# A change to a kernel

A Trainium2 kernel in raw Bass. Each change is traced through the code before it is run; then its result is given, and at the end why.

## The inputs

From the reference program:

~~~python
kernel_name = 'mk_gps_d1_gnn_r8_a39a78'
~~~

The reference program's inputs, by name, type and shape:

~~~text
x: float32 [6250, 256]
src: int32 [100000]
dst: int32 [100000]
L0_gnn_W: float32 [256, 256]
L0_gnn_conv_bias: float32 [256]
L0_gnn_ln_weight: float32 [256]
L0_gnn_ln_bias: float32 [256]
L0_gnn_prelu_a: float32 [1]
L0_mix_t: float32 [4]
L0_mix_w_qkv: float32 [256, 384]
L0_mix_mem_kv: float32 [2, 4, 32, 4]
L0_mix_w_out: float32 [128, 256]
L0_mix_b_out: float32 [256]
L0_mix_g_out: float32 [256]
L0_mix_g_pre: float32 [256]
L0_ffn_gamma: float32 [256]
L0_ffn_beta: float32 [256]
L0_ffn_Wr: float32 [256, 8]
L0_ffn_br: float32 [8]
L0_ffn_W1: float32 [8, 256, 512]
L0_ffn_b1: float32 [8, 512]
L0_ffn_W2: float32 [8, 512, 256]
L0_ffn_b2: float32 [8, 256]
~~~

## The kernel

This version passes the check below. Parts that the changes do not touch are left out, as marked.

~~~python
import concourse.bass as bass
from concourse import mybir
from contextlib import ExitStack
f32, i32, bf16, f16 = mybir.dt.float32, mybir.dt.int32, mybir.dt.bfloat16, mybir.dt.float16
i16 = mybir.dt.int16
ALU, ACT, AX = mybir.AluOpType, mybir.ActivationFunctionType, mybir.AxisListType
P = 128
N, E, D = 6250, 100000, 256
NX, HID, EPS = 8, 512, 1e-5
HEADS, DH, MEM = 4, 32, 4
KC = D // P
HC = HID // P
T = -(-N // P)
TAIL = N - (T - 1) * P
NP = T * P
GC = 4
GE = GC * P
NG = -(-E // GE)
GH = NG // 2
WIN = 96
# ... lines 21 to 26 stand in the diff
DW = 8
DLIM = P - DW
MD = ND * GC
GQ = NG - ND
FIRST = (1 - GQ) % 4
ZR = 6
WC = 2
NWC = -(-T // WC)
ACCW = N + P
assert ACCW >= (N // WIN + 1) * WIN and ND < GH and NG == 2 * GH and NG == 4 * T and NC % (2 * OHC) == 0 and T % 4 == 1
# ... lines 37 to 40 left out
assert (NTILE - 1) % 4 == 0
IB = 7
NB = 7
assert 2 * T == 2 * NB * IB
ZS = 16
UN = 4
U = T // UN
W1ROW = KC * HID + HC
def build(nc, a_x, a_src, a_dst, a_gw, a_cb, a_lnw, a_lnb, a_pre, a_wqkv, a_mk, a_mv, a_wout, a_bout,
          a_gout, a_gpre, a_gamma, a_beta, a_wr, a_br, a_w1, a_w2, a_b2, a_out):
# ... lines 51 to 53 left out
    with ExitStack() as ctx:
        def sb(name, shape, dt=f32):
            return ctx.enter_context(nc.sbuf_tensor(name, shape, dt))
        def semaphore(phase, name):
            phase.append(nc.alloc_semaphore(name))
            return phase[-1]
# ... lines 60 to 63 left out
        R2 = sb("R2", [P, KC * NP])
        R3 = sb("R3", [P, KC * ACCW])
        RG = sb("RG", [P, 4 * W1ROW])
        x_all = R1[:, 0:T * D].rearrange("p (t f) -> p t f", f=D)
        zT = R2[:, :].rearrange("p (k n) -> p k n", k=KC)
        y_all = x_all
        o_all = x_all
        adj = [R1[:, b * T * P:(b + 1) * T * P].rearrange("p (j n) -> p j n", n=P) for b in range(2)]
        def o_tile(t):
            return zT[:, :, bass.ds(t * P, P)]
# ... lines 74 to 76 left out
        grows = RG[:, 0:16 * D].rearrange("p (s f) -> p s f", f=D)
        dstrel = sb("dstrel", [P, NG + 1, GC])
        dslow = R1[:, 0:NC].rearrange("p (g c) -> p g c", c=GC)
        gw = RG[:, 4 * D:6 * D].rearrange("p (k n) -> p k n", k=KC)
        cbias, lnw, lnb = (RG[:, k * D:(k + 1) * D] for k in (6, 7, 8))
        stats = RG[:, 9 * D:9 * D + 6 * T].rearrange("p (t s) -> p t s", s=6)
        mv = RG[:, 9 * D + 6 * T:9 * D + 8 * T].rearrange("p (t s) -> p t s", s=2)
# ... lines 84 to 99 left out
        valid = sb("valid", [P, 1])
        negbig = sb("negbig", [P, 1])
        wqkv = sb("wqkv", [P, KC, 384])
        gpre = sb("gpre", [P, KC])
        gamma = sb("gamma", [P, KC])
        beta = sb("beta", [P, KC])
        wr = sb("wr", [P, KC, NX])
        wout = sb("wout", [P, D])
        cw = wout
        bout = sb("bout", [P, D])
        gout = sb("gout", [P, D])
        pre = sb("pre", [P, 1])
        brr = sb("brr", [P, NX])
        mk = sb("mk", [P, MEM])
        mvv = sb("mvv", [P, MEM])
        deg = sb("deg", [P, T])
        dinv = sb("dinv", [P, T])
        rstd = sb("rstd", [P, T])
        zs_s = sb("zs_s", [P, T])
        zs_b = sb("zs_b", [P, T])
        cq = sb("cq", [P, T])
        x1s = sb("x1s", [P, T])
        x1b = sb("x1b", [P, T])
        ssq = sb("ssq", [P, T])
        sa = sb("sa", [P, T])
        sc = sb("sc", [P, T])
        sd = sb("sd", [P, T])
        slot = sb("slot", [P, 4, D])
# ... lines 128 to 140 left out
            def done(self, ins):
                self.n = self.n + 1
                ins.then_inc(self.s, 1)
                self.eng.wait_ge(self.s, self.n)
# ... lines 145 to 149 left out
        tmpf = R3[:, 5120:6144].rearrange("p (h e) -> p h e", h=2)
        dT = R3[:, 6144:6144 + NC].rearrange("p (g c) -> p g c", c=GC)
        dTi = R3[:, 7000:7000 + NC].bitcast(i32)
        hiI = R3[:, 7800:7800 + NC].bitcast(i32)
        loI = R3[:, 8600:8600 + NC].bitcast(i32)
# ... lines 155 to 164 stand in the diff
        root3, val3, tmp3 = (RG[:, 3560 + 3 * T * k:3560 + 3 * T * (k + 1)] for k in range(3))
        negmean, total_x = sd[:, :], sa[:, :]
        iwin_i = slotb[:, 1, 0:P].bitcast(i32)
        cols = sb("cols", [P, 16])
# ... lines 169 to 173 left out
        TWICE = 2 * FULL - E
        assert 0 <= TWICE < GE
        phase = []
        with nc.Block() as block:
# ... lines 178 to 183 stand in the diff
            dv = semaphore(phase, "p_dve_order")
            pl = semaphore(phase, "p_pool_order")
            rel_ok = semaphore(phase, "p_rel_ready")
            tr_ok = semaphore(phase, "p_transposed")
# ... lines 188 to 191 left out
            oh_ok = semaphore(phase, "p_onehots_ready")
            oh_free = semaphore(phase, "p_onehots_free")
            deg_ok = semaphore(phase, "p_deg_ready")
            slow_ok = semaphore(phase, "p_outside_ready")
            slow_out = semaphore(phase, "p_outside_stored")
            root_in = semaphore(phase, "p_root_in")
            root_ok = semaphore(phase, "p_root_done")
            aff_ok = semaphore(phase, "p_affine_ready")
            z_ok = semaphore(phase, "p_z_ready")
            sum_ok = semaphore(phase, "p_sums")
# ... lines 202 to 205 left out
            def _(sp):
                for src_, dst_, sem_ in ((a_dst, dst_ld, d_in), (a_src, src_ld, e_in)):
                    for h, at in enumerate((0, E - FULL)):
                        sp.dma_start(dst_[0:GH, h, :], src_[at:at + FULL].rearrange("(p e) -> p e", e=GE)).then_inc(sem_, 16)
                sp.wait_ge(pads, 1)
                for k in range(7):
                    lo, hi = 7 * k, min(7 * k + 7, T - 1)
# ... lines 213 to 218 stand in the diff
                    sp.wait_ge(z_ok, q * 4 + 4)
                    sp.dma_start(table[bass.ds(q * (4 * P), 4 * P), :].rearrange("(t p) f -> p t f", p=P),
                                 zslot[:, 4 * h:4 * h + 4, :]).then_inc(tw[h], 16)
                with nc.sync.Fori(0, T // ZS) as i:
                    for h in range(4):
                        write(i * 4 + h, h)
                sp.wait_ge(z_ok, T)
                sp.dma_start(table[(T - 1) * P:N, :], zslot[0:TAIL, 0, :]).then_inc(tw[0], 16)
                for h in range(4):
# ... lines 228 to 269 stand in the diff
                    for u in range(UN):
# ... lines 271 to 277 stand in the diff
                        act.wait_ge(tw[h], turn * 16)
                        act.wait_ge(zt_ps, q * 4 - 12)
                    for u in range(4):
                        act.activation(zslot[:, 4 * h + u, :],
                                       x_all[:, bass.ds(q * 4 + u, 1), :].rearrange("p a f -> p (a f)"),
                                       ACT.Identity, bias=zs_b[:, bass.ds(q * 4 + u, 1)],
                                       scale=zs_s[:, bass.ds(q * 4 + u, 1)]).then_inc(z_ok, 1)
                for h in range(4):
                    z_tiles(h, h, 0)
                with nc.scalar.Fori(1, T // ZS) as i:
# ... lines 288 to 291 left out
                act.activation(zslot[:, 0, :], x_all[:, T - 1, :], ACT.Identity, bias=zs_b[:, T - 1:T],
                               scale=zs_s[:, T - 1:T]).then_inc(z_ok, 1)
            @block.gpsimd
            def _(pool):
                n = 0
                def step(ins):
                    nonlocal n
                    n += 1
                    ins.then_inc(pl, 1)
                    pool.wait_ge(pl, n)
                step(nc.gpsimd.memset(ident[:, :], 0.0))
                step(nc.gpsimd.affine_select(out=ident[:, :], in_=ident[:, :], compare_op=ALU.not_equal, fill=1.0,
                                             base=0, pattern=[[-1, P]], channel_multiplier=1))
                pool.sem_inc(const, 1)
                step(nc.gpsimd.iota(iox[:, :, :], pattern=[[1, P], [0, OHC]], base=0, channel_multiplier=0,
                                    allow_small_or_imprecise_dtypes=True))
                step(nc.gpsimd.iota(iwin_i, pattern=[[1, P]], base=0, channel_multiplier=0))
                step(nc.gpsimd.tensor_copy(iwin[:, :], iwin_i))
                pool.sem_inc(const, 1)
                step(nc.gpsimd.memset(ones[:, :], 1.0))
                step(nc.gpsimd.affine_select(out=tri[:, :], in_=ones[:, :], compare_op=ALU.is_gt, fill=0.0,
                                             base=0, pattern=[[1, P]], channel_multiplier=-1))
                step(nc.gpsimd.affine_select(out=valid[:, :], in_=ones[:, 0:1], compare_op=ALU.is_gt, fill=0.0,
                                             base=TAIL, pattern=[[0, 1]], channel_multiplier=-1))
                step(nc.gpsimd.memset(inblk, 0.0))
                for a, b in DBLK:
                    step(nc.gpsimd.tensor_copy(inblk[:, a:b], ident[:, a:a + 1].to_broadcast([P, b - a])))
                step(nc.gpsimd.affine_select(out=isd[:, 0:1], in_=ones[:, 0:1], compare_op=ALU.is_gt, fill=0.0,
                                             base=ND, pattern=[[0, 1]], channel_multiplier=-1))
                step(nc.gpsimd.affine_select(out=isd[:, 1:2], in_=ones[:, 0:1], compare_op=ALU.is_ge, fill=float(WIN // DW),
                                             base=-ND, pattern=[[0, 1]], channel_multiplier=1))
                pool.sem_inc(const, 1)
# ... lines 324 to 330 stand in the diff
                    pool.wait_ge(zt_ok, t + 5)
                    nc.gpsimd.tensor_copy(acc[:, :, bass.ds(t * P, P)], zT[:, :, bass.ds(t * P, P)]).then_inc(pl, 1)
                with nc.gpsimd.Fori(0, U) as i:
                    for u in range(0, UN, 2):
                        own_rows(i * UN + u)
                pool.wait_ge(zt_ok, T + 4)
                nc.gpsimd.tensor_copy(acc[:, :, (T - 1) * P:N], zT[:, :, (T - 1) * P:N]).then_inc(pl, 1)
# ... lines 338 to 344 stand in the diff
                    if n == 1:
                        pe.wait_ge(const, 3)
                        pe.wait_ge(least_ok, 1)
                        nc.tensor.matmul(ps[6][0:GH, 500:501], inblk[0:GH, 0:GH], least[0:GH, 0:1], start=True,
# ... lines 349 to 358 left out
                pe.wait_ge(tr_ev, 1)
                for k in range(GC + 1):
                    last = nc.tensor.transpose(ps[0][0:1, k * GH:(k + 1) * GH], cols[0:GH, 4 + k:5 + k],
                                               ident[0:GH, 0:GH])
# ... lines 363 to 371 stand in the diff
                        last.then_inc(oh_free, 1)
                nc.tensor.matmul(ps[7][:, 0:T], zeroB, zeroB[:, 0:T], start=False, stop=True).then_inc(deg_ok, 1)
                def flip(t, u):
                    pe.wait_ge(z_ok, t + 1)
# ... lines 376 to 380 left out
                with nc.tensor.Fori(0, T // ZS) as i:
# ... lines 382 to 385 left out
            def _(v):
                nc.vector.memset(x_all[:, T - 1, :], 0.0).then_inc(pads, 1)
                nc.vector.memset(dstrel[:, NG, :], -1.0)
                nc.vector.memset(zeroB, 0.0).then_inc(oh_ok, 1)
                ch = Chain(v, dv)
                v.wait_ge(d_in, 16 * 2)
                h = slice(0, GH)
# ... lines 393 to 404 left out
                ch.done(nc.vector.tensor_scalar(cut[h, :], cols[h, 4:8], float(DLIM), None, ALU.is_gt))
# ... lines 406 to 415 left out
                v.wait_ge(e_in, 16 * 2)
                ch.done(nc.vector.tensor_copy(srcf[h, :, :], src_ld[h, :, :]))
                v.sem_inc(rel_ok, 1)
                ch.done(nc.vector.tensor_scalar(tmpf[h, :, :], dstf[h, :, :], float(N), None, ALU.is_lt))
# ... lines 420 to 428 left out
                ch.done(nc.vector.tensor_copy(hiB, hiI))
                ch.done(nc.vector.tensor_copy(loB, loI))
                v.wait_ge(tr_ev, 4)
                nc.vector.tensor_scalar(slowT[:, 0:ND, :], dstrel[:, 0:ND, :], float(DW), -1e6, ALU.is_lt, ALU.mult)
                ch.done(nc.vector.tensor_scalar(slowT[:, ND:NG, :], dstrel[:, ND:NG, :], float(WIN), -1e6, ALU.is_lt,
# ... lines 434 to 437 left out
                ch.done(nc.vector.tensor_copy(base_i[0:1, :], ps[6][0:1, 0:NG]))
                ch.done(nc.vector.tensor_scalar(off_i[0:1, :, :].rearrange("p c g -> p (c g)"), ps[0][0:1, 0:GC * GH], 0.0,
                                                float(DLIM), ALU.max, ALU.min))
                ch.done(nc.vector.tensor_copy(first_i[0:1, :], ps[0][0:1, GC * GH:(GC + 1) * GH]))
# ... lines 442 to 493 stand in the diff
                    nc.vector.tensor_copy(zT[:, :, bass.ds(t * P, P)],
                                          ps[u][:, 0:D].rearrange("p (k n) -> p k n", k=KC)).then_inc(zt_ok, 1)
                with nc.vector.Fori(0, U) as i:
                    for u in range(UN):
                        if u % 2 == 1:
                            v.wait_ge(zt_ps, i * UN + (u + 1))
                            nc.vector.tensor_copy(acc[:, :, bass.ds((i * UN + u) * P, P)],
                                                  ps[u][:, 0:D].rearrange("p (k n) -> p k n", k=KC))
                        keep(i * UN + u, u)
                keep(T - 1, 0)
        over(phase)
        rs = cq
# ... lines 506 to 514 left out
        spare = slot[:, 2:4, :].rearrange("p s f -> p (s f)")
        hotk = [ohk[:, 0, :], ohk[:, 1, :], spare[:, 0:196].bitcast(bf16), spare[:, 196:392].bitcast(bf16)]
        hots = [ohs[:, 0, :], ohs[:, 1, :], ohs[:, 2, :], spare[:, 392:392 + P // 2].bitcast(bf16)]
        xring = [slot[:, 0, :], slot[:, 1, :], slotb[:, 0, :]]
# ... lines 519 to 531 left out
        def share(q, lo, hi, n):
            if not lo <= q < hi:
                return range(0)
            return range(n * (q - lo) // (hi - lo), n * (q - lo + 1) // (hi - lo))
# ... lines 536 to 538 left out
        def chunks(q):
            for (g0, g1), lo, hi in zip(DBLK, BUILT, BUILT[1:]):
                for m in share(q, lo, hi, (g1 - g0) * GC):
# ... lines 542 to 548 left out
        def block_of(m):
            return next(b for b, (g0, g1) in enumerate(DBLK) if m < g1 * GC)
        phase = []
        with nc.Block() as block:
# ... lines 553 to 587 left out
            sq_ok = semaphore(phase, "a_o_squared")
# ... lines 589 to 592 left out
            root_in = semaphore(phase, "a_root_in")
            root_ok = semaphore(phase, "a_root_done")
# ... lines 595 to 597 left out
            def _(sp):
# ... lines 599 to 618 left out
                sp.dma_start(cbias, a_cb.unsqueeze(0).to_broadcast([P, D])).then_inc(late, 16)
                sp.dma_start(lnw, a_lnw.unsqueeze(0).to_broadcast([P, D])).then_inc(late, 16)
                sp.wait_ge(pe_done, GQ - 1)
                sp.dma_start(lnb, a_lnb.unsqueeze(0).to_broadcast([P, D])).then_inc(late, 16)
                sp.wait_ge(late, 16 * 4)
            @block.gpsimd
            def _(pool):
                for q in range(GQ):
                    if q >= 4:
                        pool.wait_ge(pe_done, q - 3)
                    for c in range(GC):
                        s = 4 * ((q + FIRST) % 4) + c
                        nc.gpsimd.indirect_dma_start(
                            out=grows[:, s, :], out_offset=None, in_=table,
                            in_offset=bass.IndirectOffsetOnAxis(ap=srci[:, ND + q, c:c + 1], axis=0),
                        ).then_inc(got[s], 16)
            @block.tensor
            def _(pe):
# ... lines 637 to 670 left out
                def keys(t):
                    if t >= 2:
                        pe.wait_ge(k_max, t - 1)
                    for k in range(KC):
                        last = nc.tensor.matmul(psA[t % 2][:, 0:P], zT[:, k, t * P:(t + 1) * P], wqkv[:, k, P:2 * P],
                                                start=k == 0, stop=k == KC - 1)
                    last.then_inc(k_ps, 1)
                def keys_values(t):
# ... lines 679 to 681 left out
                    for k in range(KC):
                        last = nc.tensor.matmul(psA[t % 2], zT[:, k, t * P:(t + 1) * P], wqkv[:, k, P:3 * P],
# ... lines 684 to 690 left out
                def queries(t):
                    if t >= 1:
                        pe.wait_ge(q_sub, t)
                    for k in range(KC):
                        last = nc.tensor.matmul(psQ, zT[:, k, t * P:(t + 1) * P], wqkv[:, k, 0:P],
# ... lines 696 to 707 left out
                def attention(q, r):
# ... lines 709 to 713 left out
                    if q == A1 + 1 and r == 2:
# ... lines 715 to 718 left out
                        nc.tensor.transpose(psA[0][0:MEM, P:2 * P], mvv[:, :], ident[:, :]).then_inc(mid_pe, 1)
# ... lines 720 to 731 left out
                    if q == C1 + 2 and r == 2:
                        pe.wait_ge(mid_dve, 5)
                        nc.tensor.matmul(psO, cnT, wout[:, :], start=True, stop=True).then_inc(mid_pe, 1)
# ... lines 735 to 754 left out
            def _(act):
                def wipe(b, j, n):
                    return act.activation(adj[b % 2][:, j:j + n, :], iwin[:, :].unsqueeze(1).to_broadcast([P, n, P]),
                                          ACT.Copy, scale=0.0)
                def wipe_used(b, zc):
                    lo, n = zc * WC, min(WC, T - zc * WC)
                    act.wait_ge(z_used, b * T + lo + n)
                    wipe(b, lo, n).then_inc(clear, 1)
                def values(t):
# ... lines 764 to 766 left out
                    act.activation(vsl[:, t % 2, 0:P], psA[t % 2][:, P:2 * P], ACT.Copy,
                                   scale=cq[:, t:t + 1]).then_inc(v_ok, 1)
                def keys_exp(t):
                    act.activation(esl[:, t % 2, :], ksl[:, t % 2, :], ACT.Exp).then_inc(ex_ok, 1)
                def q_power(t):
                    act.wait_ge(q_sub, t + 1)
                    act.activation(qsl[:, t % 2, :], qsl[:, t % 2, :], ACT.Exp, scale=cq[:, t:t + 1]).then_inc(q_exp, 1)
                def qt_out(t):
# ... lines 775 to 777 left out
                    act.activation(qtl[:, t % 2, :], psT, ACT.Copy).then_inc(qt_ok, 1)
                def square(t):
                    act.wait_ge(o_ok, t + 1)
                    act.activation(halved(junk), o_tile(t), ACT.Square,
                                   accum_out=ssq[:, t:t + 1]).then_inc(sq_ok, 1)
                    act.wait_ge(sq_ok, t + 1)
                def x_plus_norm(t):
                    act.wait_ge(xs_in[t % XR], t // XR * 16 + 16)
                    act.activation(xring[t % XR], xring[t % XR], ACT.Identity, scale=x1s[:, t:t + 1],
                                   bias=x1b[:, t:t + 1]).then_inc(xb_ok, 1)
                for b in range(2):
                    wipe(b, 0, T).then_inc(clear, 1)
                def block_out(b):
                    act.wait_ge(z_used, (b + 1) * T)
                    act.activation(block_rows(b), halved(psD[:, 0:D]), ACT.Copy).then_inc(blk_cp, 1)
                for q in range(GQ):
# ... lines 794 to 798 left out
                    for r in range(4):
# ... lines 800 to 804 left out
                        if q == A1 and r == 2:
                            act.wait_ge(m_ok, 1)
                            act.activation(emk, mk[:, :], ACT.Exp, bias=negM).then_inc(mem_ok, 1)
# ... lines 808 to 818 left out
                        if q == B1 and r == 0:
                            square(T - 1)
                            act.wait_ge(root_in, 1)
                            act.activation(sa[:, :], sc[:, :], ACT.Sqrt).then_inc(root_ok, 1)
# ... lines 823 to 825 left out
            def _(v):
                ch = Chain(v, dv)
                def onehots(q):
                    if q >= 2:
                        v.wait_ge(pe_done, q - 1)
                    nc.vector.tensor_tensor(
                        S_t[:, q % 2, :, :], dstrel[:, ND + q, :].unsqueeze(2).to_broadcast([P, GC, WIN]),
                        iwin[:, 0:WIN].unsqueeze(1).to_broadcast([P, GC, WIN]), ALU.is_equal).then_inc(s_ok, 1)
                def add(q, blocks):
# ... lines 835 to 840 left out
                    win = acc[:, :, bass.ds(at, WIN)]
                    nc.vector.tensor_tensor(win, win, window(q % 2), ALU.add).then_inc(acc_ok, 1)
                def add_block(b, groups):
# ... lines 844 to 846 left out
                    win = acc[:, :, bass.ds(at, P)]
                    nc.vector.tensor_tensor(win, win, halved(psD[:, D:2 * D]), ALU.add).then_inc(blk_ok, 1)
                def chunk_onehots(m):
                    if m >= 4:
                        v.wait_ge(cnt_ps, m - 3)
                    nc.vector.tensor_scalar(hotk[m % 4], iokey[:, :], key[:, m:m + 1], None, ALU.is_equal)
                    nc.vector.tensor_scalar(hots[m % 4], iokey[:, 0:P], slo[:, m:m + 1], None,
                                            ALU.is_equal).then_inc(key_ok, 1)
                def chunk_add(m):
# ... lines 856 to 862 left out
                    win = adj[b % 2][:, :, bass.ds(at, DW)]
                    nc.vector.tensor_tensor(win, win, psK[m % 2][:, 0:T * DW].rearrange("p (j w) -> p j w", w=DW),
                                            ALU.add).then_inc(cnt_ok, 1)
                def keys_max(t):
                    v.wait_ge(k_ps, t + 1)
                    scale = cq[:, t:t + 1]
# ... lines 869 to 875 left out
                def keys_less_max(t):
# ... lines 877 to 879 left out
                    nc.vector.scalar_tensor_tensor(ksl[:, t % 2, :], psA[t % 2][:, 0:P], cq[:, t:t + 1], mrow, ALU.mult,
# ... lines 881 to 890 left out
                def query_less_max(t):
                    v.wait_ge(q_top, t + 1)
                    nc.vector.tensor_tensor(heads(qsl[:, t % 2, :]), heads(psQ),
                                            top(t).unsqueeze(2).to_broadcast([P, HEADS, DH]),
# ... lines 895 to 898 left out
                def query_inverse(t):
                    v.wait_ge(q_sum, t + 1)
                    nc.vector.reciprocal(tot(t), tot(t)).then_inc(q_inv, 1)
                def query_norm(t):
# ... lines 903 to 905 left out
                    nc.vector.tensor_tensor(heads(ksl[:, t % 2, :]), heads(qsl[:, t % 2, :]),
                                            tot(t).unsqueeze(2).to_broadcast([P, HEADS, DH]), ALU.mult).then_inc(q_n, 1)
                def out_row(t):
                    v.wait_ge(o_ps, t + 1)
                    nc.vector.tensor_tensor(o_tile(t), halved(psO), halved(bout[:, :]), ALU.add).then_inc(o_ok, 1)
                def attention_norm(t):
                    nc.vector.scalar_tensor_tensor(o_tile(t), o_tile(t), rs[:, t:t + 1], halved(gout[:, :]), ALU.mult,
# ... lines 913 to 917 left out
                def attention(q, r):
                    for t in quarter(share(q, A0, A1, T), r):
                        keys_max(t)
                    if q == A1 and r == 2:
# ... lines 922 to 925 left out
                        ch.done(nc.vector.tensor_reduce(small[:, 2:3], mk[:, :], AX.X, ALU.max))
# ... lines 927 to 941 left out
                    if q == C1 and r == 2:
                        v.wait_ge(cx_ok, T)
                        ch.done(nc.vector.reciprocal(small[:, 3:4], psC[:, P:P + 1]))
# ... lines 945 to 975 left out
                    if q == B1 and r == 0:
                        v.wait_ge(sq_ok, T)
                        ch.done(nc.vector.tensor_scalar(sc[:, :], ssq[:, :], 1e-24, None, ALU.max))
                        v.sem_inc(root_in, 1)
                    if q == B1 + 1 and r == 0:
                        v.wait_ge(root_ok, 1)
# ... lines 982 to 1027 left out
        phase = []
        with nc.Block() as block:
# ... lines 1030 to 1034 left out
            sum_ok = semaphore(phase, "s_added")
# ... lines 1036 to 1045 left out
            def _(pool):
                flag = nc.gpsimd.value_load(flag_i[0:1, 0:1], min_val=0, max_val=1)
                with nc.gpsimd.If(flag > 0):
                    with nc.gpsimd.Fori(0, NG) as g:
                        pool.wait_ge(sum_ok, g * SW + 1)
# ... lines 1051 to 1079 left out
            def _(v):
                v.sem_inc(sum_ok, 1)
                flag = nc.vector.value_load(flag_i[0:1, 0:1], min_val=0, max_val=1)
                with nc.vector.If(flag > 0):
                    v.wait_ge(slow_in, 16)
                    with nc.vector.Fori(0, NG) as g:
# ... lines 1086 to 1089 left out
                        with nc.vector.Fori(0, SW) as w:
                            nc.vector.tensor_tensor(S_t[:, 0, :, :], dcur.unsqueeze(2).to_broadcast([P, GC, WIN]),
                                                    iwin[:, 0:WIN].unsqueeze(1).to_broadcast([P, GC, WIN]),
                                                    ALU.is_equal).then_inc(hot_ok, 1)
                            v.wait_ge(hot_ok, g * SW + w + 1)
                            nc.vector.tensor_scalar(dcur, dcur, float(-WIN), None, ALU.add).then_inc(dv, 1)
# ... lines 1096 to 1099 left out
                            v.sem_inc(sum_ok, 1)
# ... lines 1101 to 1152 left out
        w_in = [semaphore(expert_phase, f"e_w{k}") for k in range(4)]
        phase = []
        with nc.Block() as block:
# ... lines 1156 to 1159 left out
            root_in = semaphore(phase, "r_root_in")
            root_ok = semaphore(phase, "r_root_done")
# ... lines 1162 to 1169 left out
            st_ok = semaphore(phase, "r_stats")
# ... lines 1171 to 1197 left out
            def _(sp):
# ... lines 1199 to 1201 left out
                sp.dma_start(b2s.rearrange("p e f -> p (e f)"), a_b2.unsqueeze(0).to_broadcast([P, NX * D])).then_inc(b2_in, 16)
                def keep_rows(h):
                    lo, n = 4 * h, min(4, T - 4 * h)
                    sp.wait_ge(n_ok, lo + n)
# ... lines 1206 to 1208 left out
                    else:
                        sp.dma_start(table[lo * P:N, :], n_rows[0:TAIL, 4 * (h % NR), :]).then_inc(keep[h % NR], 16)
# ... lines 1211 to 1213 left out
                for t in range(2):
                    e = nc.sync.value_load(eid_i[0:1, t:t + 1], min_val=0, max_val=NX - 1)
                    sp.dma_start(w1r[:, t, :], a_w1[bass.ds(e, 1), :, :].rearrange("a p f -> (a p) f")).then_inc(w_in[t], 16)
# ... lines 1217 to 1292 left out
            def _(act):
                act.wait_ge(root_in, 1)
                act.activation(small[:, 30:31], small[:, 31:32], ACT.Sqrt).then_inc(root_ok, 1)
                def negative(t):
# ... lines 1297 to 1299 left out
                    act.activation(slotb[:, t % 2, :], slot[:, t % 2, :], ACT.Relu, scale=-1.0).then_inc(ng_ok, 1)
                def flipped(t):
# ... lines 1302 to 1304 left out
                    act.activation(slot[:, 2 + t % 2, :], psF[t % 2][:, 0:D], ACT.Copy).then_inc(f_ok, 1)
# ... lines 1306 to 1310 left out
                act.wait_ge(root_in, 2)
                act.activation(sa[:, :], sc[:, :], ACT.Sqrt).then_inc(root_ok, 1)
                act.wait_ge(aff, 1)
                def norm(t):
# ... lines 1315 to 1317 left out
                    act.activation(n_rows[:, t % (4 * NR), :], o_all[:, t, :], ACT.Identity, scale=zs_s[:, t:t + 1],
                                   bias=zs_b[:, t:t + 1]).then_inc(n_ok, 1)
# ... lines 1320 to 1327 left out
            def _(pool):
                nc.gpsimd.tensor_copy(betas, beta[:, :].unsqueeze(2).to_broadcast([P, KC, P])).then_inc(g_ok, 1)
# ... lines 1330 to 1336 left out
                def residual(t):
                    pool.wait_ge(v_ok, t + 1)
                    nc.gpsimd.tensor_tensor(o_tile(t), o_tile(t), halved(slot[:, t % 2, :]), ALU.add).then_inc(xa_ok, 1)
# ... lines 1340 to 1342 left out
            def _(v):
# ... lines 1344 to 1393 left out
                v.sem_inc(root_in, 1)
                v.wait_ge(root_ok, 1)
# ... lines 1396 to 1420 left out
                def x_stats(t):
                    v.wait_ge(x_ok, t + 1)
                    nc.vector.bn_stats(stats[:, t, :], o_all[:, t, :]).then_inc(st_ok, 1)
                def x_stats_joined(t):
                    v.wait_ge(st_ok, t + 1)
# ... lines 1426 to 1436 left out
                mean, var = mv[:, :, 0], mv[:, :, 1]
                ch.done(nc.vector.tensor_scalar(sc[:, :], var, 1.0 + EPS, EPS * EPS, ALU.mult, ALU.add))
                v.sem_inc(root_in, 1)
                v.wait_ge(root_ok, 2)
# ... lines 1441 to 1510 left out
                def place(r):
# ... lines 1512 to 1515 left out
                    nc.vector.tensor_tensor(hi1[r % 2], hi16[:, here].unsqueeze(1).to_broadcast(wide), iox16[:, 0:NTILE, :],
                                            ALU.is_equal).then_inc(pl_hot, 1)
# ... lines 1518 to 1550 left out
        phase = expert_phase
        with nc.Block() as block:
            x_in = [semaphore(phase, f"e_x{k}") for k in range(4)]
# ... lines 1554 to 1563 left out
            def _(sp):
                def fetch(t, s):
                    e = nc.sync.value_load(eid_i[0:1, bass.ds(t, 1)], min_val=0, max_val=NX - 1)
                    sp.wait_ge(h_ok, t + 1)
                    sp.dma_start(w1r[:, s, :], a_w1[bass.ds(e, 1), :, :].rearrange("a p f -> (a p) f")).then_inc(w_in[s], 16)
# ... lines 1569 to 1572 left out
                for s in range(4):
                    sp.wait_ge(w_in[s], 16 * (LOOPS + (1 if s < 2 else 0)))
            @block.tensor
            def _(pe):
                pe.sem_inc(u_ok, 2)
                pe.sem_inc(y_ps, 2)
                def flip(t, s, turn):
                    pe.wait_ge(x_in[s], turn * 16 + 16)
# ... lines 1581 to 1585 left out
                def hidden(t, s, turn):
                    pe.wait_ge(w_in[s], turn * 16 + 16)
# ... lines 1588 to 1656 left out
            def _(pool):
                def gather(t):
                    pool.wait_ge(u_ok, max(t - 1, 1))
                    nc.gpsimd.indirect_dma_start(
                        out=xr[:, t % 4, :], out_offset=None, in_=table,
                        in_offset=bass.IndirectOffsetOnAxis(ap=gat[:, t:t + 1], axis=0)).then_inc(x_in[t % 4], 16)
# ... lines 1663 to 1669 left out
                for t in range(NTILE):
                    if t + 4 < NTILE:
                        gather(t + 4)
                    elif t + 4 == NTILE:
                        pool.wait_ge(u_ok, NTILE - 1)
                        nc.gpsimd.indirect_dma_start(
                            out=xr[:, 1, :], out_offset=None, in_=table,
                            in_offset=bass.IndirectOffsetOnAxis(ap=gat[:, 0:1], axis=0)).then_inc(x_in[1], 16)
# ... lines 1678 to 1684 left out
        phase = []
        with nc.Block() as block:
# ... lines 1687 to 1719 left out
            def _(act):
                with nc.scalar.Fori(0, T // RS) as i:
                    for s in range(RS):
                        act.wait_ge(ok, i * RS + (s + 1))
                        act.dma_start(a_out[bass.ds((i * RS + s) * P, P), :], pairs[:, s, 0:D]).then_inc(stored[s], 16)
# ... lines 1725 to 1757 left out
~~~

## The check

Each version is built for the chip and then run in the instruction-level simulator with its race detector on. The run must end, and the outputs must be finite and agree with the reference within bounds. A version can fail by a data race, a semaphore race, a deadlock, NaN or inf, wrong values, a read of memory that it has not written, or a refusal by the build. The simulator fills memory that was never written with NaN and refuses most reads of bytes that still belong to an earlier tile. The race detector takes semaphore waits and drains, with what follows from them, as order. Queue order serves between TensorE's matmuls and transposes, except in the row-tile case below; on another engine it does not order a compute instruction's write after an earlier compute instruction's read, whatever the distance. It also counts as data races, when nothing orders them, two engines on one PSUM bank and 32-partition quadrant, reads included; two matmuls from different row tiles of one tiling mode into one bank and quadrant; and two Pool instructions in which different Q7 cores both read or both write the same 16 partitions, the cores being counted from each operand's start partition. A wait on an engine's compute instruction covers its earlier compute instructions. Most reads of SBUF or PSUM bytes last written under another tensor's name are refused, padding included.

## Change 1, to the kernel above

~~~diff
--- before.py
+++ after.py
@@ -21,6 +21,8 @@
 NC = NG * GC
 OHC = 14
 OHB = NC // OHC
+OHR = 4
+assert OHB % OHR == 0
 DBLK = ((0, 27), (27, 38), (38, 46), (46, 53), (53, 59), (59, 65), (65, 70))
 ND = DBLK[-1][1]
 NDB = len(DBLK)
@@ -155,10 +157,10 @@
         hiB = R3[:, 9400:9400 + NC // 2].bitcast(bf16)
         loB = R3[:, 9800:9800 + NC // 2].bitcast(bf16)
         iox = RG[:, 0:P * OHC // 2].bitcast(bf16).rearrange("p (j c) -> p j c", c=OHC)
-        ohlo = [RG[:, 1000 + 1300 * k:1000 + 1300 * k + P * OHC // 2].bitcast(bf16)
-                .rearrange("p (j c) -> p j c", c=OHC) for k in range(2)]
-        ohhi = [RG[:, 1900 + 1300 * k:1900 + 1300 * k + T * OHC // 2].bitcast(bf16)
-                .rearrange("p (j c) -> p j c", c=OHC) for k in range(2)]
+        ohlo = [R2[:, 1250 * k:1250 * k + P * OHC // 2].bitcast(bf16).rearrange("p (j c) -> p j c", c=OHC)
+                for k in range(OHR)]
+        ohhi = [R2[:, 1250 * k + 900:1250 * k + 900 + T * OHC // 2].bitcast(bf16).rearrange("p (j c) -> p j c", c=OHC)
+                for k in range(OHR)]
         slowT = R3[:, 10200:10200 + NC].rearrange("p (g c) -> p g c", c=GC)
         zeroB = slotb[:, 0, 0:P // 2].bitcast(bf16)
         zslot = RG[:, 0:ZS * D].rearrange("p (s f) -> p s f", s=ZS)
@@ -178,6 +180,9 @@
             pads = semaphore(phase, "p_pads")
             d_in = semaphore(phase, "p_dst_in")
             e_in = semaphore(phase, "p_src_in")
+            st_sum = semaphore(phase, "p_variance")
+            st_inv = semaphore(phase, "p_stat_inverse")
+            st_ok = semaphore(phase, "p_stats_ready")
             x_in = [semaphore(phase, f"p_x_in{k}") for k in range(7)]
             w_in = semaphore(phase, "p_weights_in")
             const = semaphore(phase, "p_const")
@@ -213,6 +218,20 @@
                     sp.dma_start(x_all[:, lo:hi, :],
                                  a_x[lo * P:hi * P, :].rearrange("(t p) f -> p t f", p=P)).then_inc(x_in[k], 16)
                 sp.dma_start(x_all[0:TAIL, T - 1, :], a_x[(T - 1) * P:N, :]).then_inc(x_in[6], 16)
+                for d_, s_ in (
+                    (wqkv[:, :, :], a_wqkv.rearrange("(k p) n -> p k n", p=P)),
+                    (gpre[:, :], a_gpre.rearrange("(p k) -> p k", k=KC)),
+                    (gamma[:, :], a_gamma.rearrange("(p k) -> p k", k=KC)),
+                    (beta[:, :], a_beta.rearrange("(p k) -> p k", k=KC)),
+                    (wr[:, :, :], a_wr.rearrange("(k p) n -> p k n", p=P)),
+                    (wout[:, :], a_wout),
+                    (bout[:, :], a_bout.unsqueeze(0).to_broadcast([P, D])),
+                    (gout[:, :], a_gout.unsqueeze(0).to_broadcast([P, D])),
+                    (pre[:, :], a_pre.unsqueeze(0).to_broadcast([P, 1])),
+                    (brr[:, :], a_br.unsqueeze(0).to_broadcast([P, NX])),
+                    (mk[:, :], a_mk), (mvv[:, :], a_mv),
+                ):
+                    sp.dma_start(d_, s_).then_inc(w_in, 16)
                 sp.wait_ge(slow_ok, 1)
                 sp.dma_start(outside, slowT.rearrange("p g c -> p (g c)")).then_inc(slow_out, 16)
                 def write(q, h):
@@ -228,42 +247,27 @@
                     sp.wait_ge(tw[h], 16 * (T // ZS + (1 if h == 0 else 0)))
             @block.scalar
             def _(act):
-                act.wait_ge(e_in, 16 * 2)
-                for d_, s_ in (
-                    (wqkv[:, :, :], a_wqkv.rearrange("(k p) n -> p k n", p=P)),
-                    (gpre[:, :], a_gpre.rearrange("(p k) -> p k", k=KC)),
-                    (gamma[:, :], a_gamma.rearrange("(p k) -> p k", k=KC)),
-                    (beta[:, :], a_beta.rearrange("(p k) -> p k", k=KC)),
-                    (wr[:, :, :], a_wr.rearrange("(k p) n -> p k n", p=P)),
-                    (wout[:, :], a_wout),
-                    (bout[:, :], a_bout.unsqueeze(0).to_broadcast([P, D])),
-                    (gout[:, :], a_gout.unsqueeze(0).to_broadcast([P, D])),
-                    (pre[:, :], a_pre.unsqueeze(0).to_broadcast([P, 1])),
-                    (brr[:, :], a_br.unsqueeze(0).to_broadcast([P, NX])),
-                    (mk[:, :], a_mk), (mvv[:, :], a_mv),
-                ):
-                    act.dma_start(d_, s_).then_inc(w_in, 16)
                 for n, dest in enumerate((dT, dstrel, srci)):
                     for h in range(2):
                         act.wait_ge(tr_ok, 2 * n + h + 1)
                         act.activation(dest[:, h * GH:(h + 1) * GH, :].rearrange("p g c -> p c g"),
                                        ps[2 * n + h][:, 0:GC * GH].rearrange("p (c g) -> p c g", c=GC),
                                        ACT.Copy).then_inc(tr_ev, 1)
-                for k in range(7):
-                    act.wait_ge(x_in[k], 16 * (2 if k == 6 else 1))
-                def sums(t, u):
-                    act.activation(slot[:, u, :], x_all[:, bass.ds(t, 1), :].rearrange("p a f -> p (a f)"),
-                                   ACT.Copy, accum_out=total_x[:, bass.ds(t, 1)]).then_inc(sum_ok, 1)
-                    act.wait_ge(sum_ok, t + 1)
+                def sums(t):
+                    if t % 7 == 0 and t // 7 < 7:
+                        act.wait_ge(x_in[t // 7], 16 * (2 if t // 7 == 6 else 1))
+                    if t >= UN:
+                        act.wait_ge(sum_ok, t - UN + 1)
+                    act.activation(slot[:, t % UN, :], x_all[:, t, :], ACT.Copy,
+                                   accum_out=total_x[:, t:t + 1]).then_inc(sum_ok, 1)
                 def squares(t, u):
+                    act.wait_ge(sum_ok, t + (T + 2 - UN))
                     act.activation(slot[:, u, :], x_all[:, bass.ds(t, 1), :].rearrange("p a f -> p (a f)"),
                                    ACT.Square, bias=negmean[:, bass.ds(t, 1)],
                                    accum_out=ssq[:, bass.ds(t, 1)]).then_inc(sum_ok, 1)
-                    act.wait_ge(sum_ok, t + (T + 2))
-                with nc.scalar.Fori(0, U) as i:
-                    for u in range(UN):
-                        sums(i * UN + u, u)
-                sums(T - 1, 0)
+                for t in range(T):
+                    sums(t)
+                act.wait_ge(sum_ok, T)
                 act.activation(negmean, total_x, ACT.Copy, scale=-1.0 / D).then_inc(sum_ok, 1)
                 act.wait_ge(sum_ok, T + 1)
                 with nc.scalar.Fori(0, U) as i:
@@ -271,7 +275,9 @@
                         squares(i * UN + u, u)
                 squares(T - 1, 0)
                 act.wait_ge(root_in, 1)
-                act.activation(root3, val3, ACT.Sqrt).then_inc(root_ok, 1)
+                act.activation(root3[:, 0:2 * T], val3[:, 0:2 * T], ACT.Sqrt).then_inc(root_ok, 1)
+                act.wait_ge(root_in, 2)
+                act.activation(root3[:, 2 * T:3 * T], deg[:, :], ACT.Sqrt).then_inc(root_ok, 1)
                 act.wait_ge(aff_ok, 1)
                 def z_tiles(q, h, turn):
                     if not (isinstance(turn, int) and turn == 0):
@@ -324,7 +330,32 @@
                 step(nc.gpsimd.iota(iokey_i, pattern=[[1, T * DW]], base=0, channel_multiplier=0))
                 step(nc.gpsimd.tensor_copy(iokey[:, :], iokey_i))
                 pool.sem_inc(const, 1)
-                pool.wait_ge(deg_ok, 1)
+                var, two = sc[:, :], slice(0, 2 * T)
+                pool.wait_ge(sum_ok, 2 * T + 1)
+                step(nc.gpsimd.tensor_scalar(var, ssq[:, :], 1.0 / D, None, ALU.mult))
+                step(nc.gpsimd.tensor_scalar(val3[:, 0:T], var, EPS, None, ALU.add))
+                pool.sem_inc(st_sum, 1)
+                pool.wait_ge(st_inv, 1)
+                step(nc.gpsimd.tensor_tensor(val3[:, T:2 * T], val3[:, T:2 * T], var, ALU.mult))
+                step(nc.gpsimd.tensor_scalar(val3[:, T:2 * T], val3[:, T:2 * T], float(D), 1e-24, ALU.mult, ALU.max))
+                pool.sem_inc(root_in, 1)
+                pool.wait_ge(w_in, 16 * 12)
+                for k in range(KC):
+                    step(nc.gpsimd.tensor_scalar(wqkv[:, k, :], wqkv[:, k, :], gpre[:, k:k + 1], None, ALU.mult))
+                step(nc.gpsimd.tensor_scalar(negbig[:, :], valid[:, :], 1e30, -1e30, ALU.mult, ALU.add))
+                pool.wait_ge(st_inv, 2)
+                step(nc.gpsimd.tensor_tensor(tmp3[:, two], root3[:, two], root3[:, two], ALU.mult))
+                step(nc.gpsimd.tensor_tensor(tmp3[:, two], tmp3[:, two], val3[:, two], ALU.mult))
+                step(nc.gpsimd.tensor_scalar(tmp3[:, two], tmp3[:, two], -0.5, 1.5, ALU.mult, ALU.add))
+                step(nc.gpsimd.tensor_tensor(rstd[:, :], root3[:, 0:T], tmp3[:, 0:T], ALU.mult))
+                step(nc.gpsimd.tensor_tensor(x1b[:, :], negmean, rstd[:, :], ALU.mult))
+                step(nc.gpsimd.tensor_tensor(cq[:, :], root3[:, T:2 * T], tmp3[:, T:2 * T], ALU.mult))
+                pool.sem_inc(st_ok, 1)
+                step(nc.gpsimd.tensor_scalar(x1s[:, :], rstd[:, :], 1.0, None, ALU.add))
+                step(nc.gpsimd.tensor_scalar(cq[:, :], cq[:, :], float(D) ** 0.5, None, ALU.mult))
+                pool.wait_ge(aff_ok, 1)
+                step(nc.gpsimd.tensor_tensor(sc[:, :], deg[:, :], dinv[:, :], ALU.mult))
+                step(nc.gpsimd.tensor_tensor(cq[:, :], cq[:, :], sc[:, :], ALU.mult))
                 pool.wait_ge(slow_out, 16)
                 nc.gpsimd.memset(acc[:, :, N:ACCW], 0.0).then_inc(pl, 1)
                 def own_rows(t):
@@ -338,7 +369,7 @@
                 pool.wait_ge(pl, n + 2 + U * UN // 2)
             @block.tensor
             def _(pe):
-                pe.sem_inc(oh_free, 2)
+                pe.sem_inc(oh_free, OHR)
                 pe.sem_inc(zt_ok, 4)
                 pe.wait_ge(const, 1)
                 for n, arr in enumerate((dstf, relf, srcf)):
@@ -363,9 +394,9 @@
                 last.then_inc(bt_ok, 1)
                 pe.wait_ge(oh_ok, 1)
                 nc.tensor.matmul(ps[7][:, 0:T], zeroB, zeroB[:, 0:T], start=True, stop=False)
-                with nc.tensor.Fori(0, OHB // 2) as i:
-                    for k in range(2):
-                        pe.wait_ge(oh_ok, i * 2 + (k + 2))
+                with nc.tensor.Fori(0, OHB // OHR) as i:
+                    for k in range(OHR):
+                        pe.wait_ge(oh_ok, i * OHR + (k + 2))
                         for c in range(OHC):
                             last = nc.tensor.matmul(ps[7][:, 0:T], ohlo[k][:, :, c], ohhi[k][:, :, c],
                                                     start=False, stop=False)
@@ -442,52 +473,40 @@
                 ch.done(nc.vector.tensor_reduce(small[0:1, 0:1], ps[6][0:1, NG:2 * NG], AX.X, ALU.max))
                 ch.done(nc.vector.tensor_scalar(flag_i[0:1, :], small[0:1, 0:1], float(WIN), None, ALU.is_ge))
                 v.wait_ge(const, 2)
-                order = ch.n
-                with nc.vector.Fori(0, OHB // 2) as i:
-                    for k in range(2):
-                        m = i * 2 + k
-                        v.wait_ge(oh_free, m + 1)
-                        lo = loB[:, bass.ds(m * OHC, OHC)].unsqueeze(1)
-                        hi = hiB[:, bass.ds(m * OHC, OHC)].unsqueeze(1)
-                        nc.vector.tensor_tensor(ohlo[k], lo.to_broadcast([P, P, OHC]), iox, ALU.is_equal)
-                        nc.vector.tensor_tensor(ohhi[k], hi.to_broadcast([P, T, OHC]), iox[:, 0:T, :],
-                                                ALU.is_equal).then_inc(oh_ok, 1)
-                def rsqrt3(outs):
-                    v.sem_inc(root_in, 1)
-                    v.wait_ge(root_ok, 1)
-                    ch.done(nc.vector.reciprocal(root3, root3))
-                    ch.done(nc.vector.tensor_tensor(tmp3, root3, root3, ALU.mult))
-                    ch.done(nc.vector.tensor_tensor(tmp3, tmp3, val3, ALU.mult))
-                    ch.done(nc.vector.tensor_scalar(tmp3, tmp3, -0.5, 1.5, ALU.mult, ALU.add))
-                    for k, out in enumerate(outs):
-                        piece = slice(k * T, (k + 1) * T)
-                        ch.done(nc.vector.tensor_tensor(out, root3[:, piece], tmp3[:, piece], ALU.mult))
-                ch.n = order
-                v.wait_ge(sum_ok, 2 * T + 1)
-                var = sc[:, :]
-                ch.done(nc.vector.tensor_scalar(var, ssq[:, :], 1.0 / D, None, ALU.mult))
-                ch.done(nc.vector.tensor_scalar(val3[:, 0:T], var, EPS, None, ALU.add))
+                def onehots(m, k):
+                    v.wait_ge(oh_free, m + 1)
+                    lo = loB[:, bass.ds(m * OHC, OHC)].unsqueeze(1)
+                    hi = hiB[:, bass.ds(m * OHC, OHC)].unsqueeze(1)
+                    nc.vector.tensor_tensor(ohlo[k], lo.to_broadcast([P, P, OHC]), iox, ALU.is_equal)
+                    nc.vector.tensor_tensor(ohhi[k], hi.to_broadcast([P, T, OHC]), iox[:, 0:T, :],
+                                            ALU.is_equal).then_inc(oh_ok, 1)
+                with nc.vector.Fori(0, OHB // OHR - 2) as i:
+                    for k in range(OHR):
+                        onehots(i * OHR + k, k)
+                v.wait_ge(st_sum, 1)
                 ch.done(nc.vector.reciprocal(val3[:, T:2 * T], val3[:, 0:T]))
-                ch.done(nc.vector.tensor_tensor(val3[:, T:2 * T], val3[:, T:2 * T], var, ALU.mult))
-                ch.done(nc.vector.tensor_scalar(val3[:, T:2 * T], val3[:, T:2 * T], float(D), 1e-24, ALU.mult,
-                                                ALU.max))
+                v.sem_inc(st_inv, 1)
+                for k in range(OHR):
+                    onehots(OHB - 2 * OHR + k, k)
+                v.wait_ge(root_ok, 1)
+                ch.done(nc.vector.reciprocal(root3[:, 0:2 * T], root3[:, 0:2 * T]))
+                v.sem_inc(st_inv, 1)
+                for k in range(OHR):
+                    onehots(OHB - OHR + k, k)
                 v.wait_ge(deg_ok, 1)
+                inv, fix = root3[:, 2 * T:3 * T], tmp3[:, 2 * T:3 * T]
                 ch.done(nc.vector.tensor_scalar(deg[:, :], ps[7][:, 0:T], 1.0, None, ALU.add))
-                ch.done(nc.vector.tensor_copy(val3[:, 2 * T:3 * T], deg[:, :]))
-                rsqrt3((rstd[:, :], cq[:, :], dinv[:, :]))
+                v.sem_inc(root_in, 1)
+                v.wait_ge(root_ok, 2)
+                ch.done(nc.vector.reciprocal(inv, inv))
+                ch.done(nc.vector.tensor_tensor(fix, inv, inv, ALU.mult))
+                ch.done(nc.vector.tensor_tensor(fix, fix, deg[:, :], ALU.mult))
+                ch.done(nc.vector.tensor_scalar(fix, fix, -0.5, 1.5, ALU.mult, ALU.add))
+                ch.done(nc.vector.tensor_tensor(dinv[:, :], inv, fix, ALU.mult))
+                v.wait_ge(st_ok, 1)
                 ch.done(nc.vector.tensor_tensor(zs_s[:, :], rstd[:, :], dinv[:, :], ALU.mult))
-                ch.done(nc.vector.tensor_tensor(zs_b[:, :], negmean, zs_s[:, :], ALU.mult))
+                ch.done(nc.vector.tensor_tensor(zs_b[:, :], x1b[:, :], dinv[:, :], ALU.mult))
                 v.sem_inc(aff_ok, 1)
-                ch.done(nc.vector.tensor_tensor(sc[:, :], deg[:, :], dinv[:, :], ALU.mult))
-                ch.done(nc.vector.scalar_tensor_tensor(cq[:, :], cq[:, :], float(D) ** 0.5, sc[:, :], ALU.mult,
-                                                       ALU.mult))
-                ch.done(nc.vector.tensor_scalar(x1s[:, :], rstd[:, :], 1.0, None, ALU.add))
-                ch.done(nc.vector.tensor_tensor(x1b[:, :], negmean, rstd[:, :], ALU.mult))
-                v.wait_ge(const, 4)
-                ch.done(nc.vector.tensor_scalar(negbig[:, :], valid[:, :], 1e30, -1e30, ALU.mult, ALU.add))
-                v.wait_ge(w_in, 16 * 12)
-                for k in range(KC):
-                    ch.done(nc.vector.tensor_scalar(wqkv[:, k, :], wqkv[:, k, :], gpre[:, k:k + 1], None, ALU.mult))
                 v.wait_ge(slow_out, 16)
                 def keep(t, u):
                     v.wait_ge(zt_ps, t + 1)
~~~

### Trace

1. Hunks in order.
 - OHR=4 and an assert on OHB.
 - `ohlo`/`ohhi` go from RG (2 slots) to R2 (4 slots).
 - New semaphores `st_sum`, `st_inv`, `st_ok`.
 - Twelve weight DMAs go from the ACT queue to SP.
 - ACT `sums` is unrolled, with waits four tiles behind; `squares` likewise.
 - The Sqrt is split in two.
 - Pool takes over most of the statistics; its `deg_ok` wait goes.
 - PE runs four one-hot slots.
 - DVE interleaves one-hots with reciprocals, keeps the degree part, and loses its `sum_ok`, `const` 4 and `w_in` waits.

2. Sizes. N=6250, T=49, NG=196, NC=784, so OHB=56 and 56%4=0. R2 has 2*6272=12544 columns. Slot k takes `ohlo` 1250k to 1250k+896 and `ohhi` 1250k+900 to 1250k+1243. Slot 3 ends at 4993. Slots are disjoint and the starts are fp32 columns, hence aligned for bf16. R2 is also zT. The left-out lines could place another view there, which the printed lines do not settle.

3. Does zT overwrite a one-hot still being read? `keep` on DVE comes after `v.wait_ge(deg_ok, 1)`. That semaphore is raised by the closing zero matmul, after all 56 groups, and the Trainium skill's TensorE page states that MATMULs complete in program order. PE has finished with the slots, so this closes.

4. One-hot ring. `pe.sem_inc(oh_free, OHR)` gives 4. DVE waits m+1: m=0..3 pass at once; m=4 needs 5, which is group 0's completion; m=55 needs 56 of an eventual 60. The Fori covers i=0..11, m=0..47; the tails take 48..51 and 52..55. PE trip i=0,k=0 waits `oh_ok` 2 (the zeroB memset plus group 0); the last, i=13,k=3, waits 52+5=57=1+56. The increment sits on the `ohhi` instruction, after the `ohlo` one on the same engine, so both are covered. All counts match.

5. Weight DMAs. The list has 12 entries, each adding 16, and only the total is awaited: `pool.wait_ge(w_in, 16 * 12)`. No partial count is trusted. Destinations are SBUF tensors of their own names. ACT's removed `e_in` wait guarded only their issue; DVE still waits `e_in` before `srcf`. Pool writes `wqkv` after the wait, with `gpre` landed.

6. ACT sums. x_in: t=0,7,...,42 wait `x_in[t//7]`; t=42 wants 32, being the k=6 load plus the tail load. The padding rows of tile 48 come from DVE's memset, ordered through `pads`, SP and the tail DMA. Is slot reuse ordered? t=4 waits 1, so sum 0 is complete; t=48 waits 45, so sum 44 is complete. Then 49, the negmean, and 50. Square t raises the count to 51+t and waits t+47: t=4 waits 51, square 0; t=48 waits 95, square 44, the previous user of slot 0. The total is 99=2T+1, which Pool waits for. Exact.

7. Statistics handshake. Pool computes var and val3[0:T], raises `st_sum`. DVE writes the reciprocal to val3[T:2T], raises `st_inv`. Pool finishes val3[T:2T], raises `root_in`; ACT takes sqrt of 0:2T, raises `root_ok`; DVE inverts root3[0:2T], raises `st_inv` to 2; Pool does the Newton step and raises `st_ok`. Each Pool step waits on `pl` and each DVE step on `dv`, so every same-engine dependency has a wait. Operands are all SBUF, as Pool requires; no step reads ps.

8. Could a wait on `root_in` be met by a different increment, now that Pool and DVE both raise it? DVE's increment comes after `v.wait_ge(root_ok, 1)`, and `root_ok` 1 comes after ACT's `wait_ge(root_in, 1)`, which only Pool can satisfy. `st_inv` 2 similarly follows Pool's use of 1. `root_ok` 2 follows DVE's own second `root_in`. Ordered.

9. Cycles. DVE's `st_sum` wait sits after m=47; Pool needs only ACT's 99 there, and ACT needs PE's transposes and x loads, all independent of later one-hots. `deg_ok` needs one-hots 0..55, issued before. Pool's `st_ok` needs `st_inv` 2, raised before DVE's last four groups. ACT's second sqrt precedes its `aff_ok` wait, and Pool's `aff_ok` wait follows `st_ok`. SP's `slow_ok` wait now follows only DMA issues. No cycle appears.

10. RG overlap. zslot covers RG 0:4096; root3, val3, tmp3 cover 3560:4001, inside zslot rows 13 to 15. ACT writes zslot after `aff_ok`. Does Pool still touch the three after that? Its last use is `cq = root3*tmp3`, before `st_ok`; later steps use rstd, cq, deg, dinv and sc only. DVE waits `st_ok` before raising `aff_ok`, and its own inv/fix are finished. tmp3 halves are disjoint: Pool 0:98, DVE 98:147. iox is last read before `deg_ok`.

11. Removed Pool `deg_ok` wait: it guarded the memset of `acc[:, :, N:ACCW]`, columns 6250:6378 and 12628:12756 of R3; dT covers 6144:6928. Pool now waits `aff_ok`, raised by DVE after its own `deg_ok` wait, so DVE's and PE's earlier reads are still covered, and the `slow_out` wait stays. Removed `const` 4 wait: `valid` is now read by Pool itself, and DVE's `st_sum` wait follows Pool's `const` work.

12. Values. zs_b = negmean*rstd*dinv as before, x1b being written before `st_ok`. cq gets sqrt(D) and then deg*dinv, the same product. deg feeds Sqrt directly in place of its copy in val3. `n` grows with the added steps, so the final `pl` wait still counts right.

13. Weighing: no fault in the printed lines. The riskiest new access is ACT's zslot write over root3/val3/tmp3 now that Pool reads them; `v.wait_ge(st_ok, 1)` ahead of `v.sem_inc(aff_ok, 1)` closes it. What remains open is an unseen view in R2. The forecast is a pass.

Verdict before the run: it passes the check (chance of passing: 82 in 100).

### Result

The version passed the check. It also gave the right result on a Trainium2 chip.

## Why change 1 passed

A near version failed with a data race:

~~~text
RaceCondition: Single-core race (core 0)
WRITE(RG) without proper synchronization with prior op READ(RG) which is Pool instruction #38, but this WRITE is only synchronized with Pool instructions through #37.
Prior Instruction I-725 :  PL TensorTensor out=[dt.float32@cq_set:[[49, 128], [1, 49]]] in=[dt.float32@RG_set+3609:[[4112, 128], [1, 49]], dt.float32@RG_set+3903:[[4112, 128], [1, 49]]] op=AluOpType.mult  update:S[p_pool_order]++1
[cut]
~~~

From that version to this one:

~~~diff
--- before.py
+++ after.py
@@ -350,6 +350,6 @@
                 step(nc.gpsimd.tensor_tensor(rstd[:, :], root3[:, 0:T], tmp3[:, 0:T], ALU.mult))
                 step(nc.gpsimd.tensor_tensor(x1b[:, :], negmean, rstd[:, :], ALU.mult))
+                step(nc.gpsimd.tensor_tensor(cq[:, :], root3[:, T:2 * T], tmp3[:, T:2 * T], ALU.mult))
                 pool.sem_inc(st_ok, 1)
-                step(nc.gpsimd.tensor_tensor(cq[:, :], root3[:, T:2 * T], tmp3[:, T:2 * T], ALU.mult))
                 step(nc.gpsimd.tensor_scalar(x1s[:, :], rstd[:, :], 1.0, None, ALU.add))
                 step(nc.gpsimd.tensor_scalar(cq[:, :], cq[:, :], float(D) ** 0.5, None, ALU.mult))
~~~

The easiest place to break is RG. `root3`, `val3` and `tmp3` span RG columns 3560 to 4001, and `zslot` is `RG[:, 0:ZS * D]`, columns 0 to 4096. ACT writes `zslot` after `act.wait_ge(aff_ok, 1)`. Before the change DVE made the last reads of these arrays and raised `aff_ok` itself; now Pool makes some of them.

Pool's last read, `step(nc.gpsimd.tensor_tensor(cq[:, :], root3[:, T:2 * T], tmp3[:, T:2 * T], ALU.mult))`, stands before `pool.sem_inc(st_ok, 1)`, and `step` waits on `pl` for its completion. DVE then takes `v.wait_ge(st_ok, 1)` before `v.sem_inc(aff_ok, 1)`, so the order reaches ACT.

The near version differs only in raising `st_ok` before that step. Its message names a Pool read of `RG_set+3609` and `RG_set+3903`, which are 3560+49 and 3854+49, with output `cq_set`. The chain then covered Pool only through #37, and the read is #38. The writer's line is cut; it is likely ACT's activation into `zslot` row 14 (3584 to 3840) or 15 (3840 to 4096).

The deciding rule, from the message, is that a wait covers an engine only up to the instruction whose completion it follows. That the near version gives wrong values on a chip is not run.

The trace in hindsight. The forecast was right. Step 10 decided it: it found the `zslot` overlap and placed the `cq` product before `st_ok`; step 13 named the chain to `aff_ok`.

False: step 1, "`squares` likewise", as to unrolling: `squares` takes the wait four tiles behind but stays in `nc.scalar.Fori`. Step 5, "guarded only their issue": ACT's `e_in` wait also stood ahead of its `tr_ev` copies. Step 9, "follows only DMA issues": `sp.wait_ge(pads, 1)` also precedes `slow_ok` on SP. Step 10, "rstd, cq, deg, dinv and sc only": a later step also writes `x1s`. None changes the finding.

Recounted and sound: `oh_ok` 57, `oh_free` 60, `sum_ok` 99, slot end 4993.

Step 2 left unseen R2 views open; the pass settles that for the simulator. Step 11's R3 columns rest on the unprinted definition of `acc`.

To carry over. When part of a computation moves to another engine and its scratch shares memory with a later buffer, check that the new engine's last scratch read completes before the semaphore increment that leads to the buffer's first write.
